# A change to a kernel

A Trainium2 kernel in Tile. Each change is traced through the code before it is run; then its result is given, and at the end why.

## The inputs

From the reference program:

~~~python
kernel_name = 'mk_metaformer_d2_conv_nhwc96_c025c0'
~~~

The reference program's inputs, by name, type and shape:

~~~text
x: float32 [8, 128, 128, 96]
L0_conv_w1: float32 [192, 96]
L0_conv_soa1_scale: float32 [1]
L0_conv_soa1_bias: float32 [1]
L0_conv_cw0: float32 [16, 9, 192, 2]
L0_conv_cw1: float32 [8, 4, 192, 2]
L0_conv_cw2: float32 [24, 13, 192, 2]
L0_conv_sp_w: float32 [48, 96]
L0_conv_bn_gamma: float32 [48]
L0_conv_bn_beta: float32 [48]
L0_conv_bn_mean: float32 [48]
L0_conv_bn_var: float32 [48]
L0_conv_fc1: float32 [36, 144]
L0_conv_mlp_scale: float32 [1]
L0_conv_mlp_bias: float32 [1]
L0_conv_fc2: float32 [576, 36]
L0_conv_w2: float32 [96, 192]
L0_ffn_W1: float32 [384, 96]
L0_ffn_b1: float32 [384]
L0_ffn_W2: float32 [96, 384]
L0_ffn_b2: float32 [96]
L1_conv_W_in: float32 [384, 96]
L1_conv_conv_w: float32 [192, 1, 3, 3]
L1_conv_conv_b: float32 [192]
L1_conv_x_proj_weight: float32 [2, 38, 192]
L1_conv_dt_projs_weight: float32 [2, 192, 6]
L1_conv_dt_projs_bias: float32 [2, 192]
L1_conv_A_logs: float32 [384, 16]
L1_conv_Ds: float32 [384]
L1_conv_W_out: float32 [96, 192]
L1_ffn_W1: float32 [384, 96]
L1_ffn_b1: float32 [384]
L1_ffn_W2: float32 [96, 384]
L1_ffn_b2: float32 [96]
~~~

## The kernel

This version passes the check below. Parts that the changes do not touch are left out, as marked.

~~~python
from contextlib import ExitStack
import concourse.bass as bass
import concourse.tile as tile
from concourse import mybir
from concourse.bass import ds
from concourse.masks import make_identity
from concourse._compat import with_exitstack
F32 = mybir.dt.float32
F16 = mybir.dt.float16
BF16 = mybir.dt.bfloat16
F8 = mybir.dt.float8e5
AF = mybir.ActivationFunctionType
ALU = mybir.AluOpType
PSUM = bass.MemoryType.PSUM
DRAM = bass.MemoryType.DRAM
B, H, W, C = 8, 128, 128, 96
L = H * W
M = 192
# ... lines 19 to 22 left out
KW = 65
FF = 384
NST = 16
NR = 6
TC = 1024
NCH = L // TC
HB = TC // W
TG = 4
NTG = H // TG
XROWS = H + 2 + HB
class Params:
    pass
def col(ap, p0=None, p1=None):
    v = ap.rearrange("(p o) -> p o", o=1)
    return v if p0 is None else v[p0:p1]
def row(ap, parts):
    n = ap.shape[0]
    return ap.rearrange("(o c) -> o c", o=1).to_broadcast([parts, n])
class Plan:
    def __init__(self):
        self.steps = []
    def __call__(self, at, f):
        self.steps.append((at, len(self.steps), f))
    def pipeline(self, at0, groups, period, steps):
        for g in groups:
            state = {}
            for at, f in steps(g):
                self(at0 + g * period + at, lambda f=f, g=g, state=state: f(g, state))
    def emit(self):
        for _, _, f in sorted(self.steps, key=lambda x: x[:2]):
# ... lines 53 to 55 left out
def norm_steps(nc, pool, at, src, dst, dtype, eps, mhalf, total=None):
    small = [128, TG, 1]
    wide = [128, TG, C]
    def sums(g, st):
        st["ln_s"] = pool.tile(small, F32, tag="ln_s", name="ln_s", bufs=8)
        nc.vector.reduce_sum(st["ln_s"], st[src], axis=mybir.AxisListType.X)
    def centre(g, st):
        st["ln_d"] = pool.tile(wide, F32, tag="ln_d", name="ln_d", bufs=4)
        nc.vector.scalar_tensor_tensor(
            st["ln_d"], st["ln_s"].to_broadcast(wide), -1.0 / C, st[src], ALU.mult, ALU.add
        )
    def square(g, st):
        st["ln_q"] = pool.tile(wide, F32, tag="ln_q", name="ln_q", bufs=3)
        nc.scalar.activation(st["ln_q"], st["ln_d"], AF.Square, scale=C**-0.5)
    def var(g, st):
        st["ln_v"] = pool.tile(small, F32, tag="ln_v", name="ln_v", bufs=4)
        nc.vector.reduce_sum(st["ln_v"], st["ln_q"], axis=mybir.AxisListType.X)
    def scale(g, st):
        st["ln_r"] = pool.tile(small, F32, tag="ln_r", name="ln_r", bufs=4)
        nc.gpsimd.tensor_scalar(st["ln_v"], st["ln_v"], eps, None, ALU.add)
        nc.gpsimd.tensor_tensor(st["ln_r"], st["ln_v"], mhalf, ALU.pow)
    def result(g, st):
        st[dst] = pool.tile(wide, dtype, tag=dst, name=dst)
        nc.vector.tensor_tensor(
            st[dst], st["ln_d"], st["ln_r"].to_broadcast(wide), ALU.mult, saturate=False
        )
    return list(zip(at, (total or sums, centre, square, var, scale, result)))
class Ffn:
    def __init__(self, nc, cpool, lpool, name, w1t, b1, w2t, b2, ident8, mhalf):
        self.nc, self.ident8, self.mhalf = nc, ident8, mhalf
        w1f = lpool.tile([C, FF], F32, name=f"{name}_w1f")
        nc.sync.dma_start(w1f, w1t)
        self.w1 = cpool.tile([C, FF], F8, name=f"{name}_w1")
        nc.vector.tensor_copy(self.w1, w1f, saturate=False)
        w2f = lpool.tile([128, FF // 128, C], F32, name=f"{name}_w2f")
        nc.sync.dma_start(w2f, w2t.rearrange("(k p) c -> p k c", p=128))
        self.w2 = cpool.tile([128, FF // 128, C], F8, name=f"{name}_w2")
        nc.vector.tensor_copy(self.w2, w2f, saturate=False)
        b1f = lpool.tile([128, FF // 128], F32, name=f"{name}_b1f")
        nc.sync.dma_start(b1f, b1.rearrange("(k p) -> p k", p=128))
        b18 = lpool.tile([128, FF // 128], F8, name=f"{name}_b18")
        nc.vector.tensor_copy(b18, b1f, saturate=False)
        self.b1 = cpool.tile([128, FF // 128], F32, name=f"{name}_b1")
        nc.vector.tensor_copy(self.b1, b18)
        b2f = lpool.tile([128, C], F32, name=f"{name}_b2f")
        nc.sync.dma_start(b2f, row(b2, 128))
        b28 = lpool.tile([128, C], F8, name=f"{name}_b28")
        nc.vector.tensor_copy(b28, b2f, saturate=False)
        self.b2 = cpool.tile([128, 1, C], F32, name=f"{name}_b2")
        nc.vector.tensor_copy(self.b2[:, 0, :], b28)
    def steps(self, pool, ring, at, src, dst, total=None):
# ... lines 107 to 109 left out
        def turn(g, st):
# ... lines 111 to 119 left out
        def turned(g, st):
# ... lines 121 to 139 left out
        def relu(k):
            def f(g, st):
# ... lines 142 to 146 left out
                else:
                    nc.vector.tensor_scalar(
                        st["ff_h2", k], st["ff_h1", k], self.b1[:, k : k + 1], 0.0, ALU.add, ALU.max
# ... lines 150 to 169 left out
        def bias2(g, st):
            st["ff_y2"] = pool.tile([128, TG, C], F16, tag="ff_y2", name="ff_y2")
            nc.gpsimd.tensor_tensor(
                st["ff_y2"], st["ff_y1"], self.b2.to_broadcast([128, TG, C]), ALU.add
            )
        def add(g, st):
            st["ff_x"] = pool.tile([128, TG, C + 1], F32, tag=dst, name=dst, bufs=3)
            st[dst] = st["ff_x"][:, :, 0:C]
            nc.gpsimd.tensor_tensor(st[dst], st[src], st["ff_y2"], ALU.add)
        return norm_steps(nc, pool, at["norm"], src, "ff_xq", F8, 1e-5, self.mhalf, total) + [
            (at["turn"], turn),
            (at["turned"], turned),
            *((at["hidden"][k], hidden(k)) for k in range(nk)),
            *((at["half"][k], half(k)) for k in range(nk)),
            *((at["relu"][k], relu(k)) for k in range(nk)),
            *((at["round8"][k], round8(k)) for k in range(nk)),
            (at["second"], second),
            (at["half2"], half2),
# ... lines 188 to 229 stand in the diff
        make_identity(nc, ident)
        ident8 = cp.tile([128, 128], F8, name="ident8")
        nc.vector.tensor_copy(ident8, ident, saturate=False)
        mhalf = cp.tile([128, TG, 1], F32, name="mhalf")
        nc.vector.memset(mhalf, -0.5)
        def load(name, src, shape):
            t = cp.tile(shape, F32, name=name)
            nc.sync.dma_start(t, src)
            return t
        cos = load("cos", p.cos, [128, 128])
        sin = load("sin", p.sin, [128, 128])
        fw = load("fw", p.fw, [128, 2 * KW])
        fh = load("fh", p.fh, [128, 2, 128])
        iw = load("iw", p.iw, [128, 128])
        rht = load("rht", p.rht, [96, 128])
        w1 = load("w1", p.w1t, [C, M])
        w2 = cp.tile([C, 2, C + 1], F32, name="w2")
        nc.sync.dma_start(w2[:, :, 0:C], p.w2t.rearrange("(k p) c -> p k c", p=C))
        nc.vector.reduce_sum(w2[:, :, C : C + 1], w2[:, :, 0:C], axis=mybir.AxisListType.X)
        spw = load("spw", p.spt, [C, SC])
        fc1a = load("fc1a", p.fc1t[0:C, :], [C, RH])
        fc1b = load("fc1b", p.fc1t[C : C + SC, :], [SC, RH])
        fc2 = load("fc2", p.fc2t, [RH, NS * M])
        win = load("win", p.wint, [C, 4 * C])
        s1 = load("s1", row(p.soa1_scale, 128), [128, 1])
        s1b = load("s1b", row(p.soa1_bias, 128), [128, 1])
        ms = load("ms", row(p.mlp_scale, RH), [RH, 1])
        mb = load("mb", row(p.mlp_bias, RH), [RH, 1])
        gam = load("gam", col(p.bn_gamma), [SC, 1])
        bet = load("bet", col(p.bn_beta), [SC, 1])
        bmean = load("bmean", col(p.bn_mean), [SC, 1])
        bvar = load("bvar", col(p.bn_var), [SC, 1])
        bns = cp.tile([SC, 1], F32, name="bns")
        nc.vector.tensor_scalar(bns, bvar, 1e-5, None, ALU.add)
        nc.gpsimd.tensor_tensor(bns, bns, mhalf[:SC, 0, :], ALU.pow)
        nc.vector.tensor_tensor(bns, bns, gam, ALU.mult)
        bnb = cp.tile([SC, 1], F32, name="bnb")
        nc.vector.tensor_tensor(bnb, bmean, bns, ALU.mult)
# ... lines 268 to 274 stand in the diff
        rsel = cp.tile([96, M, 1], F32, name="rsel")
        xsum = cp.tile([128, NTG, TG, 1], F32, name="xsum")
        def tokens(x, b, g):
            return x[ds(b, 1), g * TG : (g + 1) * TG, :, :].rearrange("o h w c -> w (o h) c")
        def first_steps(b, wk, at):
            def load(g, st):
                st["x"] = wk.tile([128, TG, C], F32, tag="ax", name="ax", bufs=3)
                nc.sync.dma_start(st["x"], tokens(p.x, b, g))
            def turn(g, st):
                st["pt"] = ring([C, TG * 128])
                for j in range(TG):
                    nc.tensor.transpose(
                        st["pt"][:, j * 128 : (j + 1) * 128], st["axn"][:, j, :], ident
                    )
            def turned(g, st):
# ... lines 290 to 293 left out
            def context(g, st):
                st["pp"] = ring([SC, TG * 128])
                nc.tensor.matmul(st["pp"], spw, st["xnt"], start=True, stop=True)
            def contexts(g, st):
# ... lines 298 to 301 left out
            def project(jj):
                def f(g, st):
                    px = st["px", jj] = ring([128, 2, M])
# ... lines 305 to 314 left out
            def relu(jj):
                def f(g, st):
                    st["r", jj] = wk.tile([128, 2, M], F32, tag="r", name="r", bufs=3)
                    nc.scalar.activation(st["r", jj], st["px", jj], AF.Relu)
                return f
            def square(jj):
                def f(g, st):
                    st["q", jj] = wk.tile([128, 2, M], F32, tag="q", name="q", bufs=3)
                    nc.scalar.activation(st["q", jj], st["r", jj], AF.Square)
                return f
            def keep(jj):
                def f(g, st):
                    h = g * TG + 2 * jj
                    nc.vector.tensor_scalar(
# ... lines 329 to 332 left out
                        ALU.mult,
                        ALU.add,
                    )
                return f
            def keep_sums(g, st):
                nc.gpsimd.tensor_copy(xsum[:, g], st["ln_s"])
            return [
                (at["load"], load),
                *norm_steps(nc, wk, at["norm"], "x", "axn", F32, 1e-6, mhalf),
                (at["turn"], turn),
                (at["turned"], turned),
                (at["context"], context),
                (at["contexts"], contexts),
                *((at["project"][j], project(j)) for j in range(2)),
                *((at["relu"][j], relu(j)) for j in range(2)),
                *((at["square"][j], square(j)) for j in range(2)),
                *((at["keep"][j], keep(j)) for j in range(2)),
                (at["keep_sums"], keep_sums),
            ]
        def gate_steps():
# ... lines 353 to 356 left out
            def means():
                nc.vector.reduce_sum(small("gs", [C, 1]), gacc, axis=mybir.AxisListType.X)
                nc.vector.tensor_scalar(small("gm", [C, 1]), st["gs"], 1.0 / L, None, ALU.mult)
                nc.vector.reduce_sum(small("ss", [SC, 1]), sacc, axis=mybir.AxisListType.X)
                nc.vector.tensor_scalar(small("sm", [SC, 1]), st["ss"], 1.0 / L, None, ALU.mult)
# ... lines 362 to 365 left out
            def hidden():
                nc.vector.tensor_scalar(small("hr", [RH, 1]), st["ph"], 0.0, None, ALU.max)
                nc.vector.scalar_tensor_tensor(
                    small("h2", [RH, 1]), st["hr"], ms, st["hr"], ALU.mult, ALU.mult
                )
                nc.vector.tensor_tensor(small("hm", [RH, 1]), st["h2"], mb, ALU.add)
                nc.vector.tensor_copy(small("hb", [RH, 96]), st["hm"].to_broadcast([RH, 96]))
            def expand(i):
                def f():
                    st["pl", i] = ring([96, M])
                    nc.tensor.matmul(
                        st["pl", i], st["hb"], fc2[:, i * M : (i + 1) * M], start=True, stop=True
                    )
                return f
            def logits(i):
                def f():
                    if i == 0:
                        small("lg", [96, NS, M])
                    nc.scalar.copy(st["lg"][:, i, :], st["pl", i])
                return f
            def largest():
                mx, lg = small("mx", [96, M]), st["lg"]
# ... lines 388 to 391 left out
            def exp():
                nc.scalar.activation(st["lg"], st["lg"], AF.Exp)
            def weights():
                sw, lg = small("sw", [96, M]), st["lg"]
                nc.vector.tensor_tensor(sw, lg[:, 0, :], lg[:, 1, :], ALU.add)
                nc.vector.tensor_tensor(sw, sw, lg[:, 2, :], ALU.add)
                nc.vector.reciprocal(sw, sw)
                for i in range(NS):
                    q = slice(32 * i, 32 * i + 32)
                    nc.vector.tensor_tensor(rsel[q, :, 0], lg[q, i, :], sw[q, :], ALU.mult)
# ... lines 402 to 411 left out
        def filter_steps(wk, at):
            G = 3
            def load(g, st):
                st["tm"] = wk.tile([96, G, 2 * KW], F32, tag="x0", name="tm", bufs=3)
                nc.sync.dma_start(st["tm"], tall[:, g * G : (g + 1) * G, :])
            def mix(g, st):
                st["tr"] = wk.tile([96, G, 2 * KW], F32, tag="axn", name="tr")
                nc.gpsimd.tensor_tensor(
                    st["tr"],
                    st["tm"],
                    rsel[:, g * G : (g + 1) * G, :].to_broadcast([96, G, 2 * KW]),
                    ALU.mult,
                )
            def resize(g, st):
                st["pc"] = ring([128, G, 2 * KW])
                nc.tensor.matmul(st["pc"], rht, st["tr"], start=True, stop=True)
            def resized(g, st):
                st["cb"] = wk.tile([128, G, 2, KW], F32, tag="x1", name="cb", bufs=3)
                nc.scalar.copy(st["cb"].rearrange("p g c k -> p g (c k)"), st["pc"])
            def fold(g, st):
                st["fo"] = wk.tile([128, G, H], F32, tag="ln_d", name="fo", bufs=4)
                x = img[:, :, g * G : (g + 1) * G].rearrange("p h i -> p i h")
                nc.vector.tensor_copy(st["fo"][:, :, 0], x[:, :, 0])
                nc.vector.tensor_tensor(
                    st["fo"][:, :, 1:KW], x[:, :, 1:KW], x[:, :, H - 1 : KW - 2 : -1], ALU.add
                )
                nc.vector.tensor_tensor(
                    st["fo"][:, :, KW:H],
                    x[:, :, 1 : KW - 1],
                    x[:, :, H - 1 : KW - 1 : -1],
                    ALU.subtract,
                )
            def along_w(g, st):
                st["pw"] = ring([128, G, 2, KW])
# ... lines 446 to 502 left out
            def imag2(g, st):
                st["lb"] = wk.tile([128, G, 128], F32, tag="q", name="lb", bufs=3)
                nc.vector.scalar_tensor_tensor(
                    st["lb"][:, :, 0:KW],
# ... lines 507 to 509 left out
                    ALU.mult,
                    ALU.subtract,
                )
            def real2(g, st):
                nc.scalar.copy(st["lb"][:, :, KW:128], st["la"][:, :, 1 : KW - 1])
            def back(g, st):
                st["pz"] = ring([128, G, H])
                for i in range(G):
# ... lines 518 to 523 left out
            def keep(g, st):
                nc.scalar.copy(
                    img[:, :, g * G : (g + 1) * G].rearrange("p h i -> p i h"), st["pz"]
                )
            return list(
                zip(
                    at,
                    (
                        load, mix, fold, along_w, resize, swapped, resized, straight, along_h,
                        by_real, by_imag, imag2, real, imag, real2, back, keep,
# ... lines 534 to 536 left out
        def token_steps(b, wk, at):
            def load(g, st):
                st["x0"] = wk.tile([128, TG, C], F32, tag="x0", name="x0", bufs=3)
                nc.sync.dma_start(st["x0"], tokens(p.x, b, g))
            def along_w(k):
                def f(g, st):
                    st["ps", k] = ring([C, TG * 128])
                    for j in range(TG):
                        nc.tensor.matmul(
                            st["ps", k][:, j * 128 : (j + 1) * 128],
# ... lines 547 to 552 left out
            def spatial(k):
                def f(g, st):
                    if "xs" not in st:
                        st["xs"] = wk.tile([C, 2, TG * 128], F32, tag="xs", name="xs")
                    if k == 0:
                        nc.scalar.copy(st["xs"][:, 0, :], st["ps", 0])
                    else:
                        nc.vector.tensor_copy(st["xs"][:, 1, :], st["ps", 1])
                return f
            def project(g, st):
# ... lines 563 to 572 left out
            def add(g, st):
                st["x1"] = wk.tile([128, TG, C], F32, tag="x1", name="x1", bufs=3)
                nc.vector.tensor_tensor(st["x1"], st["x0"], st["po"][:, :, 0:C], ALU.add)
            def total(g, st):
                st["ln_s"] = wk.tile([128, TG, 1], F32, tag="ln_s", name="ln_s", bufs=8)
                nc.vector.tensor_tensor(
                    st["ln_s"], xsum[:, g], st["po"][:, :, C : C + 1], ALU.add
                )
            def total2(g, st):
                st["ln_s"] = st["ff_x"][:, :, C : C + 1]
                nc.vector.reduce_sum(st["ln_s"], st["x2"], axis=mybir.AxisListType.X)
            def store(g, st):
                nc.sync.dma_start(tokens(x2d, b, g), st["ff_x"])
            def turn(g, st):
                st["pt"] = ring([C, TG * 128])
                for j in range(TG):
                    nc.tensor.transpose(
                        st["pt"][:, j * 128 : (j + 1) * 128], st["xn"][:, j, :], ident
                    )
            def turned(g, st):
                st["xnt"] = wk.tile([C, TG * 128], F32, tag="xnt", name="xnt")
                nc.scalar.copy(st["xnt"], st["pt"])
                st["xz"] = wk.tile([128, 3, TG, W], F32, tag="xz", name="xz")
            def inner(k):
                def f(g, st):
                    st["pi", k] = ring([128, TG, W])
# ... lines 599 to 614 left out
            def store_inner(g, st):
                r0 = 1 + g * TG
                for src, lo, hi in ((st["xz"][:, 0], 0, 128), (st["xz"][0:64, 1], 128, M)):
                    nc.sync.dma_start(
                        xcd[ds(b, 1), lo:hi, r0 : r0 + TG, :].rearrange("o d h w -> d (o h) w"), src
                    )
            def store_gate(g, st):
                t0 = g * TG * W
                for src, lo, hi in ((st["xz"][64:128, 1], 0, 64), (st["xz"][:, 2], 64, M)):
                    nc.sync.dma_start(
                        zsd[ds(b, 1), lo:hi, t0 : t0 + TG * W].rearrange("o d t -> d (o t)"),
                        src.rearrange("d h w -> d (h w)"),
                    )
            return [
                (at["load"], load),
                *((at["along_w"][k], along_w(k)) for k in range(2)),
                *((at["spatial"][k], spatial(k)) for k in range(2)),
                (at["project"], project),
                (at["residual"], add),
# ... lines 634 to 636 left out
                (at["turn2"], turn),
                (at["turned2"], turned),
# ... lines 639 to 646 left out
        FIRST = {
            "load": -29.0,
            "norm": (-15.78, -11.23, -10.56, -9.16, -4.64, -2.13),
            "turn": 0.85,
            "turned": 3.56,
            "context": 4.98,
            "contexts": 6.38,
            "project": (14.51, 4.60),
            "relu": (16.78, 5.33),
            "square": (21.32, 5.64),
            "keep": (23.44, 6.39),
            "keep_sums": 3.0,
        }
        NEXT = {
            **FIRST,
            "project": (5.9, 4.60),
            "relu": (6.9, 5.33),
            "square": (7.4, 5.64),
            "keep": (8.4, 6.39),
        }
        LAST = {
            **FIRST,
            "norm": (-15.78, -15.1, -14.4, -13.5, -12.8, -11.0),
            "turn": -10.1,
            "turned": -8.9,
            "context": -6.7,
            "contexts": -5.4,
            "project": (-5.8, -7.7),
            "relu": (-4.8, -6.7),
# ... lines 676 to 682 stand in the diff
        TOKEN = {
            "load": -16.0,
            "along_w": (0.00, -0.98),
            "spatial": (0.01, -0.58),
            "project": 2.08,
            "residual": 3.68,
            "norm": (2.54, 3.95, 4.45, 5.32, 6.49, 7.14),
            "turn": 12.69,
            "turned": 14.63,
            "hidden": (14.96, 17.32, 14.81),
            "half": (17.29, 18.23, 15.77),
            "relu": (18.51, 20.50, 18.27),
            "round8": (21.50, 21.62, 19.12),
            "second": 23.44,
            "half2": 24.09,
            "bias2": 24.30,
            "add": 25.95,
# ... lines 700 to 704 left out
            "inner0": 42.86,
            "inner1": 46.90,
            "silu1": 47.78,
            "silu2": 41.75,
            "store_inner": 48.5,
            "store_gate": 49.5,
        }
        plan = Plan()
        def first(b, at0, period, early, hasty, last):
            kinds = [first_steps(b, wk, at) for at in (early, hasty, last)]
            def steps(g):
                return [(t, own(f)) for t, f in kinds[max(0, g - NTG + 3)]]
            plan.pipeline(at0, range(NTG), period, steps)
            at0 += (NTG - 1) * period
            for t, f in gate_steps():
# ... lines 720 to 726 stand in the diff
                at += (M // 3 - 1) * 3.6 + 16.6
                if b < B - 1:
                    begin = first(b + 1, at, 11.6, FIRST, NEXT, LAST)
                tsteps = token_steps(b, wk, TOKEN)
                plan.pipeline(at, range(NTG), 11.6, lambda g: tsteps)
                at = begin
            plan.emit()
def tile_parts(bp, t):
    if t < 2:
        return [(slice(0, 128), 2 * bp + t, slice(0, 128))]
    return [(slice(64 * q, 64 * q + 64), 2 * bp + q, slice(128, M)) for q in range(2)]
def scan_layer(tc, p, x2d, xcd, zsd, ud, yfd, dld, bcd, out):
    nc = tc.nc
    HALF = TC // 2
    NG = NST // 4
    NB = M // 32
    with ExitStack() as ctx:
        cp = ctx.enter_context(tc.tile_pool(name="scc", bufs=1))
        ident = cp.tile([128, 128], F32, name="ident")
        make_identity(nc, ident)
        ident8 = cp.tile([128, 128], F8, name="ident8")
# ... lines 748 to 823 stand in the diff
        def kind(t):
            return 0 if t < 2 else 1
        def conv_steps(plan, bp, c, slots):
            def load(t, st):
                def f():
                    xin = wk.tile([128, HB + 2, W + 2], F32, tag="xin", name="xin")
                    nc.gpsimd.memset(xin[:, :, 0:1], 0.0)
                    nc.gpsimd.memset(xin[:, :, W + 1 : W + 2], 0.0)
                    for q, b, ch in tile_parts(0, t):
                        nc.sync.dma_start(
                            xin[q, :, 1 : W + 1],
                            xcd[ds(bp * 2 + b, 1), ch, c * HB : c * HB + HB + 2, :].rearrange(
                                "o d h w -> (o d) h w"
                            ),
# ... lines 838 to 840 left out
            def taps(t, st, i, js):
                def f():
                    if js[0] == 0:
                        st["pv"] = ps1.tile([128, HB // 2, W], F32, tag="pp", name="pv")
                    for j in js:
                        r = i * (HB // 2) + j // 3
                        nc.tensor.matmul(
                            st["pv"],
                            cdiag[:, kind(t), j, :],
                            st["xin"][:, r : r + HB // 2, j % 3 : j % 3 + W],
# ... lines 851 to 854 left out
            def evict(t, st, i, hs):
                def f():
                    if i == 0:
                        st["pre"] = w1.tile([128, TC], F32, tag="pre", name="pre")
                    nc.scalar.activation(
# ... lines 860 to 862 left out
                        bias=cbt[:, kind(t) : kind(t) + 1],
# ... lines 864 to 870 left out
            def store(t, st):
                def f():
                    nc.sync.dma_start(ud[bp % 2, t, :, c * TC : (c + 1) * TC], st["pre"])
                return f
            for t, begin in enumerate(slots):
                st = {}
                plan(begin[0] - 9, load(t, st))
                for at, (i, hs) in zip(begin, halves()):
                    for n, js in enumerate(((0, 1), (2, 3), (4, 5), (6, 7), (8,))):
# ... lines 880 to 883 left out
        def prepare_steps(plan, bp, d, c, k, at0):
            k.u, k.du = [None] * 3, [None] * 3
            def load(t):
                k.u[t] = w1.tile([128, TC], F32, tag=f"u{t}", name="u")
                nc.sync.dma_start(k.u[t], ud[bp % 2, t, :, c * TC : (c + 1) * TC])
            def project(i, hs):
                def f():
                    if i == 0:
                        k.bc = w1.tile([NX, TC], F32, tag="bc", name="bc")
                    px = ps1.tile([NX, HALF], F32, tag="pp", name="px")
                    for t in range(3):
                        nc.tensor.matmul(
                            px, xpw[:, d, t, :], k.u[t][:, hs], start=(t == 0), stop=(t == 2)
# ... lines 897 to 901 left out
            def store_bc():
                nc.sync.dma_start(bcd[k.s], k.bc[0 : 4 * NST])
            def delta(t, st, i, hs):
                def f():
# ... lines 906 to 908 left out
                    pd = ps1.tile([128, HALF], F32, tag="pp", name="pd")
                    nc.tensor.matmul(
                        pd, dtw[4 * NST : NX, d, t, :], k.bc[4 * NST : NX, hs], start=True, stop=True
# ... lines 912 to 914 left out
            def parts(t, st, hs):
                bias = dtb[:, d, kind(t) : kind(t) + 1]
                nc.scalar.activation(st["e"][:, hs], st["pd"], AF.Abs, bias=bias)
                nc.scalar.activation(st["r"][:, hs], st["pd"], AF.Relu, bias=bias)
            def exp(st):
                nc.scalar.activation(st["e"], st["e"], AF.Exp, scale=-1.0)
# ... lines 921 to 925 left out
            def lost(st):
                nc.vector.scalar_tensor_tensor(
                    st["e"], st["w"], -1.0, st["e"], ALU.add, ALU.subtract
# ... lines 929 to 931 left out
            def add(st):
                nc.gpsimd.tensor_tensor(st["w"], st["w"], st["r"], ALU.add)
            def store(t, st):
                nc.sync.dma_start(dld[k.s, t], st["w"])
            def mul(t, st):
                k.du[t] = w1.tile([128, TC], F32, tag=f"du{t}", name="du")
                nc.gpsimd.tensor_tensor(k.du[t], st["w"], k.u[t], ALU.mult)
            for t, at in ((0, 0.4), (1, 3.2), (2, 4.2)):
                plan(at0 + at, lambda t=t: load(t))
            for i, hs in halves():
                plan(at0 + 9.2 + 1.3 * i, project(i, hs))
                plan(at0 + 10.2 + 1.1 * i, lambda hs=hs: projected(hs))
            plan(at0 + 12, store_bc)
            for t, at in ((0, PREP[0]), (2, PREP[1]), (1, PREP[2])):
                st = {}
                for i, hs in halves():
                    plan(at0 + at["delta"][i], delta(t, st, i, hs))
                    plan(at0 + at["delta"][i] + 0.6, lambda t=t, st=st, hs=hs: parts(t, st, hs))
                for what, f in (
                    ("exp", exp), ("onep", onep), ("lost", lost), ("log", log), ("sub", sub),
                    ("add", add),
                ):
                    plan(at0 + at[what], lambda f=f, st=st: f(st))
                plan(at0 + at["mul"], lambda t=t, st=st: mul(t, st))
                plan(at0 + at["store"], lambda t=t, st=st: store(t, st))
        def scan_steps(plan, bp, d, c, k, at0, share):
            bt, ct = {}, {}
            def states(what, b2, j):
                lo = what * NST + b2 * NST + 4 * j
                return (
                    bcd[k.s, lo : lo + 4, :]
# ... lines 963 to 965 left out
            def load_b(b2, j):
                def f():
                    x = bt[b2, j] = wk.tile([128, 2, TC], F32, tag="bt", name="bt", bufs=3)
                    for i in range(2):
                        nc.sync.dma_start(x[:, i, :], states(0, b2, j + i))
                return f
            def load_c(b2, j):
                def f():
                    x = ct[b2, j] = wk.tile([128, TC], F32, tag="ct", name="ct", bufs=5)
                    nc.sync.dma_start(x, states(2, b2, j))
# ... lines 976 to 1047 left out
            def keep(un):
# ... lines 1049 to 1113 left out
            prs = []
# ... lines 1115 to 1156 left out
        def finish_steps(plan, bp, c, prs, i, at0, x2_at, at):
            st = {}
            b2 = prs[0]["b2"]
# ... lines 1160 to 1164 left out
            def load():
                st["x2"] = wk.tile([128, 2, 2, C + 1], F32, tag="x2", name="x2", bufs=3)
                nc.sync.dma_start(st["x2"], tokens(x2d))
            def project():
                po = st["po"] = ps1.tile([128, 2, 2, C + 1], F32, tag="pp", name="po")
                nc.tensor.matmul(po, ident, st["x2"], start=True, stop=False)
                for r in range(2):
                    t = slice(i * 256 + r, (i + 1) * 256, 2)
                    for m, pr in enumerate(prs):
                        nc.tensor.matmul(
                            po[:, :, r, :],
                            pr["yo"][:, t],
                            wo[:, pr["ch"] // 64],
# ... lines 1178 to 1183 left out
                st["x3"] = wk.tile([128, TG, C + 1], F32, tag="x3", name="x3", bufs=3)
                nc.scalar.copy(st["x3"], st["po"].rearrange("p h r c -> p (h r) c"))
            def mean():
                st["s"] = small("ln_s")
                nc.gpsimd.tensor_scalar(
                    st["s"], st["x3"][:, :, C : C + 1], -1.0 / C, None, ALU.mult
# ... lines 1190 to 1204 left out
            def scale():
                nc.gpsimd.tensor_scalar(st["v"], st["v"], 1.0 / C, 1e-5, ALU.mult, ALU.add)
                nc.gpsimd.tensor_tensor(st["v"], st["v"], mhalf, ALU.pow)
                nc.gpsimd.tensor_tensor(st["s"], st["s"], st["v"], ALU.mult)
            def norm(js):
# ... lines 1210 to 1222 left out
            def turn():
# ... lines 1224 to 1232 left out
            def turned():
# ... lines 1234 to 1252 left out
            def relu(k):
# ... lines 1254 to 1264 left out
                st["py"] = ps1.tile([128, TG, C], F32, tag="pp", name="py")
# ... lines 1266 to 1277 left out
            def bias2():
                nc.gpsimd.tensor_tensor(
                    st["y1"], st["y1"], ffn.b2.to_broadcast([128, TG, C]), ALU.add
                )
            def add():
                st["xo"] = wk.tile([128, 2, 2, C], F32, tag="x2", name="xo", bufs=3)
                nc.gpsimd.tensor_tensor(
# ... lines 1285 to 1287 left out
                    ALU.add,
# ... lines 1289 to 1291 left out
            steps = (
                project, residual, mean, var((0, 1)), var((2, 3)), scale, norm((0, 1)),
                norm((2, 3)), turn, turned,
                *(f(k) for k in range(nk) for f in (hidden, half, relu, round8)),
                second, half2, bias2, add,
            )
            plan(at0 + x2_at, load)
            for t, f in zip(at, steps, strict=True):
                plan(at0 + t, f)
            plan(at0 + at[-1] + 2.2, store)
        jobs = [(0, c) for c in range(NCH)] + [(1, c) for c in reversed(range(NCH))]
        UN = 12 * NG
        PREP = tuple(
            {
                "delta": (a0, a1), "exp": e, "onep": e + 0.2, "lost": e + 1.5, "log": e + 2.2,
                "sub": s0, "add": s1, "mul": m, "store": s1 + 1.1,
# ... lines 1308 to 1315 left out
        def conv_slots(bp, n):
            ahead = [2] * 3
            slots = SLOTS
            if bp > 0 and n < 2:
                ahead = [18] * 3
            elif bp > 0 and n == 2:
                ahead = [18, 18, 2]
                slots = ((3.2, 14.3), (19.0, 30.1), SLOTS[2])
            n += len(jobs) * bp
            return [tuple(UN * (n - a) + x for x in s) for a, s in zip(ahead, slots)]
        SHARE = (1, 2, 3, 4, 7, 10)
        GATE = (9.9, 17.9, 25.9, 37.3, 41.9, 50.5)
        FINISH = (
# ... lines 1329 to 1331 left out
                53.2)),
                (27.5, (40.2, 43.2, 43.8, 44.4, 45.2, 46.2, 49.2, 50.2, 51.2, 51.8, 54.2, 54.8,
                55.2, 55.4, 55.2, 56.2, 56.4, 56.6, 63.2, 63.8, 64.2, 65.2, 70.6, 71.4, 73.2,
                76.2)),
            ),
            (
                (43.5, (52.2, 54.2, 54.8, 55.2, 56.3, 57.2, 60.2, 61.2, 62.2, 62.8, 66.2, 66.8,
                68.2, 69.2, 68.2, 69.2, 69.4, 70.2, 69.6, 70.2, 71.2, 71.4, 74.2, 75.2, 77.2,
                78.2)),
                (55.5, (64.2, 65.6, 66.2, 68.2, 68.2, 76.2, 77.2, 77.2, 78.2, 78.8, 79.4, 80.2,
                80.4, 80.6, 80.6, 81.2, 81.4, 82.2, 81.6, 82.2, 82.4, 83.2, 83.8, 84.6, 85.2,
                89.4)),
            ),
        )
# ... lines 1346 to 1351 stand in the diff
                    plan(UN * (first - 8), lambda: nc.vector.memset(h0[:, 0], 0.0))
                    plan(UN * (first + 8), lambda: nc.vector.memset(h0[:, 1], 0.0))
                for n, (d, c) in enumerate(jobs):
                    k = Params()
                    k.s = n % 4
                    at0 = UN * (first + n)
                    share = SHARE if d == 0 and (bp == 0 or n > 0) else ()
                    prs = scan_steps(plan, bp, d, c, k, at0, share)
# ... lines 1360 to 1367 stand in the diff
                        conv_steps(plan, bp, c, conv_slots(bp, n))
            plan.emit()
@with_exitstack
def kernel_body(ctx: ExitStack, tc: tile.TileContext, p: Params, out: bass.AP):
    nc = tc.nc
    dp = ctx.enter_context(tc.tile_pool(name="scratch", bufs=1, space=DRAM))
    tall = dp.tile([96, M, 2 * KW], F32, name="tall")
    x2d = dp.tile([B, H, W, C + 1], F32, name="x2d")
    xcd = dp.tile([B, M, XROWS, W], F32, name="xcd")
    zsd = dp.tile([B, M, L], F32, name="zsd")
    ud = dp.tile([2, 3, 128, L], F32, name="ud")
# ... lines 1379 to 1395 stand in the diff
    t = abs(t)
    if t <= 1.0:
        return (a + 2) * t**3 - (a + 3) * t**2 + 1.0
    if t < 2.0:
        return a * t**3 - 5 * a * t**2 + 8 * a * t - 4 * a
    return 0.0
def _constants():
    import numpy as np
    def resize(old, new):
        r = np.zeros((new, old), np.float32)
        for j in range(new):
            s = j * (old - 1) / (new - 1)
            f = int(np.floor(s))
            for k in range(-1, 3):
# ... lines 1410 to 1414 left out
    fw = np.concatenate([cos[:, :KW], -sin[:, :KW]], 1) / 128
    fh = np.stack([np.concatenate([cos[:KW], s * sin[1 : KW - 1]], 0) for s in (1, -1)], 1)
    fh[KW - 1] /= 2
    k = np.full((KW, 1), 2.0)
    k[0] = k[KW - 1] = 1.0
    iw = np.concatenate([k * cos[:KW], -2 * sin[1 : KW - 1]], 0) / 128
    rht = np.zeros((96, H))
    rwt = np.zeros((96, KW))
    for s in range(NS):
        rht[32 * s : 32 * s + CWH[s]] = resize(CWH[s], H).T
        rwt[32 * s : 32 * s + CWW[s]] = resize(CWW[s], KW).T
    selx = np.zeros((128, 4, 128))
    sely = np.zeros((128, 32))
    for j in range(32):
        for i in range(4):
            sely[4 * j + i, j] = 1
            for r in range(4):
                selx[32 * r + j, r, 4 * j + i] = 1
    made = {"cos": cos, "sin": sin, "fw": fw, "fh": fh, "iw": iw, "rht": rht, "rwt": rwt, "selx": selx, "sely": sely}
    return {n: np.ascontiguousarray(a, dtype=np.float32) for n, a in made.items()}
def kernel(**inputs):
# ... lines 1436 to 1439 left out
    given = {
# ... lines 1441 to 1459 left out
        "conv_w": a["L1_conv_conv_w"].reshape(M, 9),
        "conv_b": a["L1_conv_conv_b"],
        "xpt": a["L1_conv_x_proj_weight"].transpose(0, 2, 1),
        "dtt": a["L1_conv_dt_projs_weight"].transpose(0, 2, 1),
        "dt_b": a["L1_conv_dt_projs_bias"].reshape(2 * M),
        "a_logs": a["L1_conv_A_logs"]
        .reshape(2, M // 32, 32, 4, 4)
        .transpose(2, 4, 0, 1, 3)
        .reshape(128, 2, M // 32, 4),
        "ds": a["L1_conv_Ds"],
        "woutt": a["L1_conv_W_out"].T,
# ... lines 1471 to 1475 left out
    for s in range(NS):
        cw = a[f"L0_conv_cw{s}"]
        given[f"cw{s}"] = cw.transpose(1, 0, 2, 3).reshape(CWW[s], CWH[s], 2 * M)
# ... lines 1479 to 1486 left out
    out = nc.dram_tensor("out_0_dram", (B, H, W, C), F32, kind="ExternalOutput").ap()
# ... lines 1488 to 1491 left out
~~~

## The check

Each version is built for the chip and then run in the instruction-level simulator with its race detector on. The run must end, and the outputs must be finite and agree with the reference within bounds. A version can fail by a data race, a semaphore race, a deadlock, NaN or inf, wrong values, a read of memory that it has not written, or a refusal by the build. The simulator fills memory that was never written with NaN and refuses most reads of bytes that still belong to an earlier tile. Tile gives a tile its slot at its first write; tiles of one tag take their slots in the order in which the code first writes them, while other ready work may be reordered; a deadlock over slots is found when the kernel is built.

## Change 1, to the kernel above

~~~diff
--- before.py
+++ after.py
@@ -188,42 +188,62 @@
             (at["bias2"], bias2),
             (at["add"], add),
         ]
-def upsample_filters(tc, p, tall):
-    nc = tc.nc
-    with ExitStack() as ctx:
+class Upsample:
+    def __init__(self, ctx, tc, p):
+        self.nc = nc = tc.nc
         one = ctx.enter_context(tc.tile_pool(name="up1", bufs=1))
-        two = ctx.enter_context(tc.tile_pool(name="up2", bufs=3))
-        psum = ctx.enter_context(tc.tile_pool(name="upp", bufs=4, space=PSUM))
+        self.two = ctx.enter_context(tc.tile_pool(name="up2", bufs=3))
+        self.psum = ctx.enter_context(tc.tile_pool(name="upp", bufs=4, space=PSUM))
         cw = one.tile([96, 32, M * 2], F32, name="cw")
-        nc.vector.memset(cw, 0.0)
-        rw = one.tile([96, KW], F32, name="rw")
-        nc.sync.dma_start(rw, p.rwt)
+        nc.vector.memset(cw[:, 0:16], 0.0)
+        nc.gpsimd.memset(cw[:, 16:32], 0.0)
+        self.rw = one.tile([96, KW], F32, name="rw")
+        nc.sync.dma_start(self.rw, p.rwt)
         for s, src in enumerate((p.cw0, p.cw1, p.cw2)):
             nc.sync.dma_start(cw[32 * s : 32 * s + CWW[s], 0 : CWH[s], :], src)
-        cwv = cw.rearrange("p h (m c) -> p h m c", c=2)
-        G = 3
+        self.cw = cw.rearrange("p h (m c) -> p h m c", c=2)
+        self.z = one.tile([128, (HB + 1) * W], F32, name="z")
+        nc.gpsimd.memset(self.z, 0.0)
+    def zero_rows(self, xcd):
+        for b in range(B):
+            for c in (slice(0, 128), slice(128, M)):
+                n = c.stop - c.start
+                self.nc.sync.dma_start(xcd[b, c, 0, :], self.z[:n, 0:W])
+                yield
+                self.nc.sync.dma_start(
+                    xcd[b, c, H + 1 : XROWS, :], self.z[:n, :].rearrange("p (h w) -> p h w", w=W)
+                )
+                yield
+    def run(self, tall, xcd):
+        nc, G = self.nc, 3
+        fills = self.zero_rows(xcd)
         for g in range(M // G):
-            ps = psum.tile([96, G, 2, KW], F32, tag="up", name="up")
+            ps = self.psum.tile([96, G, 2, KW], F32, tag="up", name="up")
             for i in range(G):
                 for c in range(2):
                     for s in range(NS):
                         q = slice(32 * s, 32 * s + CWW[s])
                         nc.tensor.matmul(
                             ps[32 * s : 32 * s + 32, i, c, :],
-                            cwv[q, :, g * G + i, c],
-                            rw[q, :],
+                            self.cw[q, :, g * G + i, c],
+                            self.rw[q, :],
                             start=True,
                             stop=True,
                         )
-            t = two.tile([96, G, 2 * KW], F32, tag="upt", name="upt")
+            t = self.two.tile([96, G, 2 * KW], F32, tag="upt", name="upt")
             nc.scalar.copy(t, ps.rearrange("p g c k -> p g (c k)"))
             nc.sync.dma_start(tall[:, g * G : (g + 1) * G, :], t)
+            if g % 2 == 1:
+                next(fills, None)
+        for _ in fills:
+            pass
 def layer0(tc, p, tall, x2d, xcd, zsd):
     nc = tc.nc
     with ExitStack() as ctx:
         cp = ctx.enter_context(tc.tile_pool(name="l0c", bufs=1))
         gp = ctx.enter_context(tc.tile_pool(name="l0g", bufs=1))
-        psum = ctx.enter_context(tc.tile_pool(name="l0p", bufs=8, space=PSUM))
+        up = ExitStack()
+        upsample = Upsample(up, tc, p)
         def ring(shape):
             return psum.tile(shape, F32, tag="ring", name="ring")
         ident = cp.tile([128, 128], F32, name="ident")
@@ -268,7 +288,10 @@
         nc.vector.tensor_tensor(bnb, bet, bnb, ALU.subtract)
         with tc.tile_pool(name="l0f", bufs=1) as lp:
             ffn = Ffn(nc, cp, lp, "f0", p.f0_w1t, p.f0_b1, p.f0_w2t, p.f0_b2, ident8, mhalf)
+        upsample.run(tall, xcd)
+        up.close()
         wk = ctx.enter_context(tc.tile_pool(name="l0w", bufs=2))
+        psum = ctx.enter_context(tc.tile_pool(name="l0p", bufs=8, space=PSUM))
         img = cp.tile([128, H, M], F32, name="img")
         gacc = cp.tile([C, NTG], F32, name="gacc")
         sacc = cp.tile([SC, NTG], F32, name="sacc")
@@ -676,7 +699,19 @@
             "square": (-4.3, -6.2),
             "keep": (2.0, 1.6),
         }
-        ALONE = {**LAST, "keep": (-3.4, -5.3)}
+        ALONE = {
+            "load": -28.0,
+            "norm": (-17.00, -16.75, -15.14, -14.73, -12.58, -11.86),
+            "turn": -9.39,
+            "turned": -8.91,
+            "context": -5.52,
+            "contexts": -4.52,
+            "project": (-7.95, -6.88),
+            "relu": (-7.42, -5.25),
+            "square": (-6.37, -5.10),
+            "keep": (-5.74, -4.34),
+            "keep_sums": -14.0,
+        }
         FILTER = (
             -8, -1.0, -0.95, 0.0, 0.7, 1.1, 1.8, 2.3, 5.0, 6.8, 7.4, 8.0, 8.4, 9.0, 10.15, 12.9, 14.7
         )
@@ -720,7 +755,7 @@
                 plan(at0 - 4.3 + t, f)
             return at0 + 10.0
         with tc.manual_schedule():
-            at = first(0, 0.0, 6.0, ALONE, ALONE, ALONE)
+            at = first(0, 0.0, 3.8, ALONE, ALONE, ALONE)
             for b in range(B):
                 steps = filter_steps(wk, FILTER)
                 plan.pipeline(at, range(M // 3), 3.6, lambda g: steps)
@@ -748,76 +783,81 @@
         nc.vector.tensor_copy(ident8, ident, saturate=False)
         mhalf = cp.tile([128, TG, 1], F32, name="mhalf")
         nc.vector.memset(mhalf, -0.5)
+        kinds = (
+            [(slice(0, 128), slice(0, 128))],
+            [(slice(0, 64), slice(128, M)), (slice(64, 128), slice(128, M))],
+        )
+        cwt = cp.tile([128, 2, 9], F32, name="cwt")
+        cbt = cp.tile([128, 2], F32, name="cbt")
+        for k, parts in enumerate(kinds):
+            for q, c in parts:
+                nc.sync.dma_start(cwt[q, k, :], p.conv_w[c, :])
+                nc.sync.dma_start(cbt[q, k : k + 1], col(p.conv_b, c.start, c.stop))
+        cdiag = cp.tile([128, 2, 9, 128], F32, name="cdiag")
+        for k in range(2):
+            for j in range(9):
+                nc.vector.tensor_scalar(
+                    cdiag[:, k, j, :], ident, cwt[:, k, j : j + 1], None, ALU.mult
+                )
         with tc.tile_pool(name="scf", bufs=1) as lp:
             ffn = Ffn(nc, cp, lp, "f1", p.f1_w1t, p.f1_b1, p.f1_w2t, p.f1_b2, ident8, mhalf)
         wk = ctx.enter_context(tc.tile_pool(name="scw", bufs=2))
         w1 = ctx.enter_context(tc.tile_pool(name="sc1", bufs=1))
         psa = ctx.enter_context(tc.tile_pool(name="scpa", bufs=2, space=PSUM))
         ps1 = ctx.enter_context(tc.tile_pool(name="scp1", bufs=1, space=PSUM))
-        wo = cp.tile([128, 3, 2, C + 1], F32, name="wo")
-        nc.vector.memset(wo, 0.0)
-        for h in range(2):
-            q = slice(64 * h, 64 * h + 64)
-            nc.sync.dma_start(wo[q, :, h, 0:C], p.woutt.rearrange("(n d) c -> d n c", d=64))
-            nc.vector.reduce_sum(
-                wo[q, :, h, C : C + 1], wo[q, :, h, 0:C], axis=mybir.AxisListType.X
-            )
+        dtb = cp.tile([128, 2, 2], F32, name="dtb")
+        NX = 4 * NST + 2 * NR
+        xpw = cp.tile([128, 2, 3, NX], F32, name="xpw")
+        dtw = cp.tile([NX, 2, 3, 128], F32, name="dtw")
+        at = cp.tile([128, 2, NB, NG], F32, name="at")
         selx = cp.tile([128, 4, 128], F32, name="selx")
-        nc.sync.dma_start(selx, p.selx)
         sely = cp.tile([128, 32], F32, name="sely")
-        nc.sync.dma_start(sely, p.sely)
-        kinds = (
-            [(slice(0, 128), slice(0, 128))],
-            [(slice(0, 64), slice(128, M)), (slice(64, 128), slice(128, M))],
-        )
-        cwt = cp.tile([128, 2, 9], F32, name="cwt")
-        cbt = cp.tile([128, 2], F32, name="cbt")
-        dtb = cp.tile([128, 2, 2], F32, name="dtb")
-        for k, parts in enumerate(kinds):
-            for q, c in parts:
-                nc.sync.dma_start(cwt[q, k, :], p.conv_w[c, :])
-                nc.sync.dma_start(cbt[q, k : k + 1], col(p.conv_b, c.start, c.stop))
-                for d in range(2):
-                    lo, hi = d * M + c.start, d * M + c.stop
-                    nc.sync.dma_start(dtb[q, d, k : k + 1], col(p.dt_b, lo, hi))
-        at = cp.tile([128, 2, NB, NG], F32, name="at")
-        nc.sync.dma_start(at, p.a_logs)
-        nc.scalar.activation(at, at, AF.Exp)
-        nc.vector.tensor_scalar(at, at, -1.0, None, ALU.mult)
-        cdiag = cp.tile([128, 2, 9, 128], F32, name="cdiag")
         ddiag = cp.tile([128, 3, 128], F32, name="ddiag")
         dsk = cp.tile([128, 2, 3], F32, name="dsk")
-        for h in range(2):
+        dsum = cp.tile([128, 3], F32, name="dsum")
+        wo = cp.tile([128, 3, 2, C + 1], F32, name="wo")
+        def prepare_constants():
+            nc.vector.memset(xpw, 0.0)
+            nc.vector.memset(dtw, 0.0)
             for d in range(2):
-                nc.sync.dma_start(
-                    dsk[64 * h : 64 * h + 64, d, :],
-                    p.ds[d * M : (d + 1) * M].rearrange("(n c) -> c n", c=64),
-                )
-        dsum = cp.tile([128, 3], F32, name="dsum")
-        nc.vector.tensor_tensor(dsum, dsk[:, 0, :], dsk[:, 1, :], ALU.add)
-        for n in range(3):
-            nc.vector.tensor_scalar(ddiag[:, n, :], ident, dsum[:, n : n + 1], None, ALU.mult)
-        for k in range(2):
-            for j in range(9):
-                nc.vector.tensor_scalar(
-                    cdiag[:, k, j, :], ident, cwt[:, k, j : j + 1], None, ALU.mult
-                )
-        NX = 4 * NST + 2 * NR
-        xpw = cp.tile([128, 2, 3, NX], F32, name="xpw")
-        nc.vector.memset(xpw, 0.0)
-        dtw = cp.tile([NX, 2, 3, 128], F32, name="dtw")
-        nc.vector.memset(dtw, 0.0)
-        for d in range(2):
-            for t in range(3):
-                for q, b, c in tile_parts(0, t):
-                    for lo, n, at0 in (
-                        (NR, NST, b * NST),
-                        (NR + NST, NST, 2 * NST + b * NST),
-                        (0, NR, 4 * NST + b * NR),
-                    ):
-                        nc.sync.dma_start(xpw[q, d, t, at0 : at0 + n], p.xpt[d, c, lo : lo + n])
-                    lo = 4 * NST + b * NR
-                    nc.sync.dma_start(dtw[lo : lo + NR, d, t, q], p.dtt[d, :, c])
+                for k, parts in enumerate(kinds):
+                    for q, c in parts:
+                        lo, hi = d * M + c.start, d * M + c.stop
+                        nc.sync.dma_start(dtb[q, d, k : k + 1], col(p.dt_b, lo, hi))
+                for t in range(3):
+                    for q, b, c in tile_parts(0, t):
+                        for lo, n, at0 in (
+                            (NR, NST, b * NST),
+                            (NR + NST, NST, 2 * NST + b * NST),
+                            (0, NR, 4 * NST + b * NR),
+                        ):
+                            nc.sync.dma_start(
+                                xpw[q, d, t, at0 : at0 + n], p.xpt[d, c, lo : lo + n]
+                            )
+                        lo = 4 * NST + b * NR
+                        nc.sync.dma_start(dtw[lo : lo + NR, d, t, q], p.dtt[d, :, c])
+        def scan_constants():
+            nc.sync.dma_start(at, p.a_logs)
+            nc.scalar.activation(at, at, AF.Exp)
+            nc.vector.tensor_scalar(at, at, -1.0, None, ALU.mult)
+            nc.sync.dma_start(selx, p.selx)
+            nc.sync.dma_start(sely, p.sely)
+            for h in range(2):
+                for d in range(2):
+                    nc.sync.dma_start(
+                        dsk[64 * h : 64 * h + 64, d, :],
+                        p.ds[d * M : (d + 1) * M].rearrange("(n c) -> c n", c=64),
+                    )
+            nc.vector.tensor_tensor(dsum, dsk[:, 0, :], dsk[:, 1, :], ALU.add)
+            for n in range(3):
+                nc.vector.tensor_scalar(ddiag[:, n, :], ident, dsum[:, n : n + 1], None, ALU.mult)
+            nc.vector.memset(wo, 0.0)
+            for h in range(2):
+                q = slice(64 * h, 64 * h + 64)
+                nc.sync.dma_start(wo[q, :, h, 0:C], p.woutt.rearrange("(n d) c -> d n c", d=64))
+                nc.vector.reduce_sum(
+                    wo[q, :, h, C : C + 1], wo[q, :, h, 0:C], axis=mybir.AxisListType.X
+                )
         h0 = cp.tile([128, 2, 12 * NG], F32, name="h0")
         def halves():
             return [(i, slice(i * HALF, (i + 1) * HALF)) for i in range(2)]
@@ -1346,6 +1386,8 @@
         with tc.manual_schedule():
             plan = Plan()
             plan(-300, lambda: nc.vector.memset(h0, 0.0))
+            plan(UN * -2 + 20, prepare_constants)
+            plan(UN * -2 + 37, scan_constants)
             for bp in range(B // 2):
                 first = len(jobs) * bp
                 if bp > 0:
@@ -1360,8 +1402,15 @@
                     if d == 1:
                         for b2 in range(2):
                             for i in range(2):
+                                x2_at, times = FINISH[b2][i]
+                                if first + n == len(jobs) * (B // 2) - 1:
+                                    x2_at = min(x2_at, 45.0)
+                                    times = [
+                                        min(t, 50.6 + 0.2 * b2 + 0.1 * i + 0.4 * m)
+                                        for m, t in enumerate(times)
+                                    ]
                                 finish_steps(
-                                    plan, bp, c, prs[3 * b2 : 3 * b2 + 3], i, at0, *FINISH[b2][i]
+                                    plan, bp, c, prs[3 * b2 : 3 * b2 + 3], i, at0, x2_at, times
                                 )
                     prepare_steps(plan, bp, d, c, k, at0 - UN)
                     if d == 0:
@@ -1379,17 +1428,6 @@
     yfd = dp.tile([6, 128, L // 2], F32, name="yfd")
     dld = dp.tile([4, 3, 128, TC], F32, name="dld")
     bcd = dp.tile([4, 4 * NST, TC], F32, name="bcd")
-    with tc.tile_pool(name="zero", bufs=1) as zp:
-        z = zp.tile([128, (HB + 1) * W], F32, name="z")
-        nc.vector.memset(z, 0.0)
-        for b in range(B):
-            for c in (slice(0, 128), slice(128, M)):
-                n = c.stop - c.start
-                nc.sync.dma_start(xcd[b, c, 0, :], z[:n, 0:W])
-                nc.sync.dma_start(
-                    xcd[b, c, H + 1 : XROWS, :], z[:n, :].rearrange("p (h w) -> p h w", w=W)
-                )
-    upsample_filters(tc, p, tall)
     layer0(tc, p, tall, x2d, xcd, zsd)
     scan_layer(tc, p, x2d, xcd, zsd, ud, yfd, dld, bcd, out)
 def _cubic(t, a=-0.75):
~~~

### Trace

1. The hunks, in the diff's order.
 - `upsample_filters` becomes class `Upsample`: pools `up1`, `up2`, `upp` (4 banks), tiles `cw`, `rw`, `z`. The `cw` memset is split over Vector and GpSimd, and `zero_rows` becomes a generator.
 - `layer0`: the up pools open after `l0c` and `l0g`. `run` and `up.close()` precede `l0w` and `l0p` (8 banks).
 - `ALONE` gets its own times, and the period goes from 6.0 to 3.8.
 - `scan_layer`: `cwt`, `cbt`, `cdiag` move ahead of the Ffn. The other constants are filled in `prepare_constants` and `scan_constants`.
 - Two plan entries are added at `UN * -2 + 20` and `+ 37`.
 - The last job's `finish_steps` get capped times.
 - `tile_metaformer_kernel` loses the zero block and the upsample call.

2. Upsample trips. g runs 0..63, and `if g % 2 == 1` gives 32 `next` calls. `zero_rows` yields 8 x 2 x 2 = 32 times, so the first trip's `next` at g=1 writes row 0 of b=0 and the one at g=63 writes the last DMA. The trailing loop only exhausts the generator. All rows formerly zeroed are still zeroed, before any scan read. `z` is fully memset and holds 9*128 floats, matching XROWS-(H+1)=9 rows. Do the split memsets cover `cw`? 0:16 and 16:32 cover all 32; the source DMAs come afterwards and Tile orders them.

3. Space. `ps` is 3*2*65*4 = 1560 B, one bank, so `upp` holds 4 banks and closes before `l0p` takes 8. `ring` reads `psum` only when called in the planned steps, after its assignment. SBUF: `up1` has 49152+260+4608 = 54020 B and `up2` 4680 B. With `img` at 98304 B and small constants the sum stays far below 208 KiB. The pools close last-in first-out: `l0f`, then up.

4. `ALONE` dependencies: load -28, sums -17, centre -16.75, square -15.14, var -14.73, scale -12.58, result -11.86, turn -9.39, turned -8.91. Project is -7.95/-6.88, relu -7.42/-5.25, square -6.37/-5.10, keep -5.74/-4.34. Each producer precedes its reader. Slots: `ax` has 3, so g+3 loads at -28+11.4 = -16.6, after centre at -16.75. `axn` with 2 slots lives 2.47 against 7.6. `xnt` lives 3.39 against 11.4. `ring` makes four tiles a period, the longest living 1.63. The last `contexts` is at at0-4.52, ahead of the gate base at0-4.3. The first filter load is at at0+2. These close by the numbers.

5. Scan constants: who writes before the first read? `h0` gives UN = 48. `prepare_constants` runs at -76; the first `prepare_steps` has at0 = -48 and projects at -38.8. `scan_constants` runs at -59, ahead of job 0 at 0. Conv reads `cdiag` and `cbt`, both written before the plan. `dtb`, `xpw`, `dtw`, `dsk` and `wo` keep the same coverage. They are `cp` tiles with no slot contention. Names `at`, `kinds` and `NX` resolve to the enclosing ones.

6. Capped finishing. The condition holds at first+n = 127. There are 26 steps, with cap `50.6 + 0.2*b2 + 0.1*i + 0.4*m`. Since the caps rise with m, a reader inside one stream still comes after its producer. Across streams:
 - (0,0): `add` stays at 53.2.
 - (0,1): residual 43.2, `add` 60.7 (cap, was 76.2).
 - (1,0): project 50.8, residual 51.2, mean 51.6, `add` 60.8.
 - (1,1): project 50.9, residual 51.3, mean 51.7, `add` 60.9.
 The last entry of GATE is 50.5, just before 50.8. The lines that make `pr["yo"]` are left out.

7. Tag `x2`, 3 slots: loads for (1,0) at 43.5 and (1,1) at 45.0 are consumed at 50.8 and 50.9. The previous job's last `xo` is stored at 91.6-48 = 43.6. `xo` of (0,0) is stored at 55.4, and the others are written at 60.7 to 60.9. Three slots suffice.

8. Tag `pp`, 1 slot: (1,1) projects at 50.9 while (1,0) is evacuated at 51.2. TensorE waits on ScalarE's copy, which depends on the project at 50.8 and takes an `x3` slot. This pair alone gives no cycle.

9. Tag `x3`, `bufs=3`. The tile is written by `nc.scalar.copy(st["x3"], ...)` in residual. It holds the residual sum, and the last sum that forms `xo` has to take it; the operand line of `add` is left out, but no other printed SBUF tile holds that sum, and GpSimd cannot read PSUM. Lives in the passing job: (0,0) to 53.2, (0,1) 43.2..76.2, (1,0) 54.2..78.2, (1,1) 65.6..89.4. At 54.2 stream (0,0) has just let go, so never more than three. In the capped job: (0,0) to 53.2, (0,1) 43.2..60.7, (1,0) 51.2..60.8, and (1,1) asks at 51.3. That is a fourth tile for three slots.

10. Does that wait resolve? The first release is the `add` of (0,0) at 53.2, `nc.gpsimd.tensor_tensor`. ScalarE's copy for (1,1) waits for it. The `mean` of (1,1), `nc.gpsimd.tensor_scalar(... st["x3"][:, :, C : C + 1] ...)`, is at 51.7 on GpSimd and reads that copy's result. GpSimd in planned order has mean at 51.7 before add at 53.2. The Trainium skill's PSUM page calls the GpSimd queue strict FIFO. So add waits behind mean, mean for the copy, and the copy for add: a closed cycle. Only reordering of `bias2` and `add` of (0,0) ahead of `mean` would open it, and this plan runs under `tc.manual_schedule()`, which by name keeps the written order. The body of `emit` is left out.

11. Weighing. Layer 0, the zero rows and the constants hold up by count. The finding is a slot cycle on `x3` in job 127, met when the kernel is built. It is certain if the planned order stands. The doubts are the left-out operand of `add` and how far the manual schedule lets work move. The forecast is a deadlock.

Verdict before the run: it deadlocks (chance of passing: 42 in 100).

### Result

The version deadlocked.

~~~text
DeadlockException: Deadlock detected!
Tile pt_175263 (needed by I-175264, InstMatmult from kernel.py::1266) is waiting for a slot of tag 'pp' of pool 'scp1' (bufs=1); all of that tag's slots are held by po_175255.
Tile x3_175270 (needed by I-175271, InstTensorCopy from kernel.py::1225) is waiting for a slot of tag 'x3' (without tag= or offset=, a tile's tag is its name) of pool 'scw' (bufs=3); all of that tag's slots are held by x3_174898, x3_175133, x3_175268.
If the tiles on a line above must be live at the same time, raise bufs= for their tag or give some of them another tag.
  line 1526, in kernel: with tile.TileContext(nc) as tc:
~~~

## Trying a fix

Steps 9 and 10 found it: `x3_175270` is the fourth tile for `bufs=3`. The held `po_175255` likely adds stream (0,1)'s turn at 51.2, waiting as `pt_175263`. The repair must stagger the caps: another `x3` slot alone leaves three streams crowding the hidden tags.

~~~diff
--- before.py
+++ after.py
@@ -1407,5 +1407,5 @@
                                     x2_at = min(x2_at, 45.0)
                                     times = [
-                                        min(t, 50.6 + 0.2 * b2 + 0.1 * i + 0.4 * m)
+                                        min(t, 50.6 + 8.2 * b2 + 4.1 * i + 0.4 * m)
                                         for m, t in enumerate(times)
                                     ]
~~~

Residuals of (1,0) and (1,1) now fall at 54.2 and 63.3, after the `add` of (0,0) at 53.2, so `x3` holds at most three. Capped `pp` tiles are written and evacuated in one order, and hidden stages of neighbouring streams barely meet. No space is added. Risks are left-out tags, the left-out line of (0,0)'s times, the early `x2` load at 45.0, and faults elsewhere in the change that the deadlock hid. These weigh less than the closed count. Chance of passing: 84 in 100.

The patched version passed the check.

The run shows that the build no longer deadlocks with the staggered caps; the patched version was not run on a chip. It cures the fault for the check. It gives up part of the squeeze: the planned `add` moves from 60.7, 60.8 and 60.9 to 64.7, 68.8 and 72.9. "The repair must stagger the caps" is unproven: a fourth `x3` slot was not tried, and the crowding is a guess at left-out lines.

## Why change 1 failed

A tile waits until a slot of its tag is released; the message states this rule. Before the change the residuals of (1,0) and (1,1) stood at 54.2 and 65.6, both after the `add` of (0,0) at 53.2, so three `x3` slots were enough. The caps move them to 51.2 and 51.3, so (1,1) asks for a fourth tile while (0,0), (0,1) and (1,0) hold the three slots. Which wait holds (0,0) itself is not shown: it is likely Pool order or a later `pp` tile.

On a chip. The build stops while the instructions are being ordered, so no program exists and nothing reaches a chip.

The trace in hindsight. The forecast was right. Step 9 decided it: four `x3` tiles for three slots at 51.3. Step 8 stopped at the two `po` tiles and missed the `turn` of (0,1) at 51.2, likely the waiting `pt` of the message. Step 10 closed the cycle through Pool order instead; the message does not show that link, and it rests on the left-out body of `emit` and on the name `tc.manual_schedule()`. The result settles one doubt: reordering did not open the cycle. The left-out operand of `add` stays unseen, though the three held `x3` slots agree with the guess. The patched version passed with the residual of (1,1) at 63.3, which fits the count.

To carry over. When planned times of overlapping streams are pulled together, recount for each tag how many tiles are live at each first write against `bufs`. Include single-slot PSUM tags whose evacuation itself needs a slot of another tag.
